# A change to a kernel

A Trainium2 kernel in raw Bass. Each change is traced through the code before it is run; then its result is given, and at the end why.

## The inputs

From the reference program:

~~~python
kernel_name = 'mk_perceiver_d2_seqx_r2_81bd69'
~~~

The reference program's inputs, by name, type and shape:

~~~text
x: float32 [4, 128, 512]
ctx_1024: float32 [4, 2048, 512]
mask_BxS2_bk0: bool [4, 2048]
L0_xattn_Wq: float32 [512, 512]
L0_xattn_bq: float32 [512]
L0_xattn_Wk: float32 [512, 512]
L0_xattn_bk: float32 [512]
L0_xattn_Wv: float32 [512, 512]
L0_xattn_bv: float32 [512]
L0_xattn_Wo: float32 [512, 512]
L0_xattn_bo: float32 [512]
L0_attn_mask: bool [1024, 1024]
L0_attn_Wq: float32 [512, 512]
L0_attn_bq: float32 [512]
L0_attn_Wk: float32 [512, 512]
L0_attn_bk: float32 [512]
L0_attn_Wv: float32 [512, 512]
L0_attn_bv: float32 [512]
L0_attn_Wo: float32 [512, 512]
L0_attn_bo: float32 [512]
L0_ffn_clip_x: float32 [1]
L0_ffn_clip_down: float32 [1]
L0_ffn_w_gate: float32 [1408, 512]
L0_ffn_w_up: float32 [1408, 512]
L0_ffn_w_down: float32 [512, 1408]
L1_xattn_ln_x_g: float32 [512]
L1_xattn_ln_x_b: float32 [512]
L1_xattn_ln_l_g: float32 [512]
L1_xattn_ln_l_b: float32 [512]
L1_xattn_Wq: float32 [512, 1024]
L1_xattn_Wkv: float32 [512, 2048]
L1_xattn_Wout: float32 [1024, 512]
L1_xattn_ln_o_g: float32 [512]
L1_xattn_ln_o_b: float32 [512]
L1_attn_W_qkv: float32 [1536, 512]
L1_attn_b_qkv: float32 [1536]
L1_ffn_w1: float32 [512, 2048]
L1_ffn_b1: float32 [2048]
L1_ffn_w2: float32 [2048, 512]
L1_ffn_b2: float32 [512]
~~~

## The kernel

This version passes the check below. Parts that the changes do not touch are left out, as marked.

~~~python
from contextlib import ExitStack
import concourse.bass as bass
from concourse import mybir
P = 128
B = 4
D = 512
KT = D // P
SKV = 2048
CH = 512
NCH = B * SKV // CH
H = 16
F0 = 1408
# ... lines 13 to 15 left out
BANK = 512
EPS = 1e-5
X_SCALE = 16.0
W_SCALE = 64.0
UNSCALE = 1.0 / (X_SCALE * W_SCALE)
# ... lines 21 to 25 left out
F16 = mybir.dt.float16
# ... lines 27 to 33 left out
def at_least(c, n):
    return c >= n if isinstance(c, int) else True
def before_last(c, n):
    return c + n < NCH if isinstance(c, int) else True
def batch_of(c):
    return c // (SKV // CH)
# ... lines 40 to 42 left out
    def sb(self, name, shape, dt=F32):
        return self.ctx.enter_context(self.nc.sbuf_tensor(f"{self.prefix}_{name}", shape, dt))
    def sem(self, name):
        SPENT.append(self.nc.alloc_semaphore(f"{self.prefix}_{name}"))
        return SPENT[-1]
# ... lines 48 to 52 left out
def layer_norm(nc, g, name, src, z, zT=None, affine=None, loads=()):
    with ExitStack() as ctx:
# ... lines 55 to 60 left out
        with nc.Block() as block:
            @block.sync
            def _(sp):
                load(sp, loads)
# ... lines 65 to 89 left out
            def _(act):
                act.wait_ge(var_done, 1)
                nc.scalar.activation(std[:], veps[:], ACT.Sqrt).then_inc(std_done, 1)
                if zT is not None:
                    for k in (0, 1):
# ... lines 95 to 97 left out
                        else:
                            nc.scalar.activation(zT[:, k, :], g.PS[:, k, :], ACT.Identity,
                                                 bias=affine[1][:, k:k + 1], scale=affine[0][:, k:k + 1])\
# ... lines 101 to 112 left out
    for dst, src, sem in loads:
        sp.dma_start(dst, src).then_inc(sem, 16)
def transpose_rows(nc, g, name, src, dst, tiles):
    with ExitStack() as ctx:
        m = Memory(nc, ctx, name)
        turned, copied_a, copied_v = m.sem("turned"), m.sem("copied_a"), m.sem("copied_v")
        with nc.Block() as block:
            @block.tensor
            def _(pe):
                for k in range(tiles):
                    for b in range(B):
                        t = nc.tensor.transpose(g.PS[:, k, b * P:(b + 1) * P],
                                                src[:, b, k * P:(k + 1) * P], g.ident[:])
                    t.then_inc(turned, 1)
            @block.scalar
            def _(act):
                for k in range(0, tiles, 2):
                    act.wait_ge(turned, k + 1)
                    nc.scalar.copy(dst[:, k, :], g.PS[:, k, :]).then_inc(copied_a, 1)
            @block.vector
            def _(dve):
                for k in range(1, tiles, 2):
                    dve.wait_ge(turned, k + 1)
                    nc.vector.tensor_copy(dst[:, k, :], g.PS[:, k, :]).then_inc(copied_v, 1)
def add_product(nc, g, name, a, w, bias, loaded):
    with ExitStack() as ctx:
# ... lines 139 to 142 left out
        with nc.Block() as block:
            @block.tensor
            def _(pe):
# ... lines 146 to 150 left out
                pe.wait_ge(loaded, 32)
# ... lines 152 to 159 left out
            def _(act):
                for k in (0, 2):
                    act.wait_ge(turned, k + 1)
                    nc.scalar.copy(aT[:, k, :], g.PS[:, k, :]).then_inc(copied_a, 1)
            @block.vector
            def _(dve):
# ... lines 166 to 168 left out
                dve.wait_ge(loaded, 32)
                for b in range(B):
                    nc.vector.tensor_tensor(g.x[:, b, :], g.x[:, b, :], bias[:], ALU.add).then_inc(based, 1)
# ... lines 172 to 174 left out
                    nc.vector.tensor_tensor(g.x[:, b, :], g.PS[:, 4 + b, :], g.x[:, b, :], ALU.add)\
                        .then_inc(added, 1)
def context_attention_0(nc, g, d):
# ... lines 178 to 213 stand in the diff
                    pe.wait_ge(loaded, 48)
                    for f in range(KT):
                        for k in range(KT):
# ... lines 217 to 222 stand in the diff
                        act.wait_ge(w_in[i], 16)
                        nc.scalar.activation(hi[:], w_raw[:, i, :], ACT.Copy, scale=W_SCALE).then_inc(w_hi_done, 1)
                    act.wait_ge(scaled, 1)
                    for f in range(KT):
# ... lines 227 to 239 stand in the diff
                    nc.vector.tensor_scalar(bqs[:], bq[:], DH ** -0.5, None, ALU.mult).then_inc(scaled, 1)
                    for i, (hi, lo) in enumerate(((wk_hi, wk_lo), (wv_hi, wv_lo))):
                        dve.wait_ge(w_hi_done, i + 1)
# ... lines 243 to 449 stand in the diff
                        for i, j in ((0, 0), (0, 1), (1, 0)):
                            for k in range(KT):
                                x = (c_hi, c_lo)[j][e]
                                if n < 4:
                                    mm = nc.tensor.matmul(out, wk[i][:, k, n * P:(n + 1) * P], x[:, k, :],
                                                          start=(step == 0), stop=(step == 11))
                                else:
                                    t = n - 4
                                    mm = nc.tensor.matmul(out, x[:, k, t * P:(t + 1) * P], wv[i][:, k, :],
# ... lines 459 to 484 stand in the diff
                                mm = nc.tensor.matmul(out, p[:, u % 4, h * P:(h + 1) * P],
                                                      v[e][:, t, 8 * half + h, :],
                                                      start=(u < 2 and h == 0 and step == 0),
                                                      stop=(u >= 6 and h == 7 and step == 2),
# ... lines 489 to 509 stand in the diff
            wo, bo, out_loaded = s.sb("wo", [P, KT, D]), s.sb("bo", [P, D]), s.sem("out_loaded")
            rec, bv = s.sb("rec", [P, B, H]), s.sb("bv", [P, D])
            loaded, rec_done, mul_done, a_done = s.sem("loaded"), s.sem("rec_done"), s.sem("mul_done"), s.sem("a_done")
            with nc.Block() as block:
                @block.sync
                def _(sp):
                    load(sp, [(bv[:], d["L0x_bv"].broadcast_to([P, D]), loaded),
                              (wo[:].rearrange("p k n -> p (k n)"), d["L0x_woT"], out_loaded),
                              (bo[:], d["L0x_bo"].broadcast_to([P, D]), out_loaded)])
                @block.vector
                def _(dve):
                    nc.vector.reciprocal(rec[:], acc[:, :, :, W - 1]).then_inc(rec_done, 1)
# ... lines 522 to 526 left out
                    dve.wait_ge(loaded, 16)
# ... lines 528 to 531 left out
def linear_attention_0(nc, g, d):
    DH, HG, W = D // H, 4, 33
    with ExitStack() as ctx:
# ... lines 535 to 538 left out
        with ExitStack() as sub:
# ... lines 540 to 542 left out
            bias, bv = s.sb("bias", [P, 2, KT]), s.sb("bv", [P, D])
            ex, pos = s.sb("ex", [P, 2 * KT, D]), s.sb("pos", [P, 2 * KT, D])
            w_in = [s.sem(f"w_in{i}") for i in range(3)]
            product, neg_done, exp_done, pos_done, phi_done = s.sem("product"), s.sem("neg_done"), s.sem("exp_done"), s.sem("pos_done"), s.sem("phi_done")
            cleared, v_done = s.sem("cleared"), s.sem("v_done")
# ... lines 548 to 555 left out
                def _(sp):
                    load(sp, [(g.gate_raw[:], d["w_gate"], g.gate_in)])
                @block.gpsimd
                def _(pool):
                    nc.gpsimd.memset(q[:], 0.0).then_inc(cleared, 1)
                    nc.gpsimd.memset(v[:, :, :, W - 1:W], 1.0).then_inc(cleared, 1)
# ... lines 562 to 578 left out
                def _(act):
                    for n in range(2 * KT):
                        act.wait_ge(neg_done, n + 1)
                        nc.scalar.activation(ex[:, n, :], ex[:, n, :], ACT.Exp).then_inc(exp_done, 1)
# ... lines 583 to 617 left out
        with ExitStack() as sub:
# ... lines 619 to 621 left out
            tri_in, scores, masked = s.sem("tri_in"), s.sem("scores"), s.sem("masked")
            outputs, den_done, rec_done, a_done = s.sem("outputs"), s.sem("den_done"), s.sem("rec_done"), s.sem("a_done")
# ... lines 624 to 627 left out
                def _(sp):
                    load(sp, [(tri[:], d["tri"], tri_in),
                              (wo[:].rearrange("p k n -> p (k n)"), d["L0a_woT"], out_loaded),
                              (bo[:], d["L0a_bo"].broadcast_to([P, D]), out_loaded)])
# ... lines 632 to 693 left out
        before = {"w_gate": 0, "w_up": FT0, "w_down": 2 * FT0}
        with nc.Block() as block:
            @block.sync
            def _(sp):
                sp.wait_ge(int_done, before["w_up"])
                sp.dma_start(raw[0][:], d["w_down"]).then_inc(loaded[0], 16)
                load(sp, loads)
# ... lines 701 to 763 left out
        scaled, w_hi_done, w_lo_done = m.sem("scaled"), m.sem("w_hi_done"), m.sem("w_lo_done")
# ... lines 765 to 780 left out
        clip_in, clip_exp, step, top_done, all_done = m.sem("clip_in"), m.sem("clip_exp"), m.sem("step"), m.sem("top_done"), m.sem("all_done")
        zq_done, turned, copied_a, copied_v = m.sem("zq_done"), m.sem("turned"), m.sem("copied_a"), m.sem("copied_v")
        gates, ups, sil_done, h_done, hmax_done = m.sem("gates"), m.sem("ups"), m.sem("sil_done"), m.sem("h_done"), m.sem("hmax_done")
        ones_set, diag_done, spread, spread_out = m.sem("ones_set"), m.sem("diag_done"), m.sem("spread"), m.sem("spread_out")
# ... lines 785 to 789 left out
            def _(sp):
                sp.dma_start(clip[:, 0:1], d["clip_x"].broadcast_to([P, 1])).then_inc(clip_in, 16)
                sp.dma_start(clip[:, 1:2], d["clip_down"].broadcast_to([P, 1])).then_inc(clip_in, 16)
# ... lines 793 to 921 left out
def context_attention_1(nc, g, d):
    HF, DH, W = 2, 64, 65
    FT = H // HF
    NT = CH // P
    UNITS = 16
    GQ = 4
    RING, S0, O0 = 3, 3, 5
# ... lines 929 to 942 left out
        q_hi, q_lo = m_.sb("q_hi", [P, B, FT, HF * P], F16), m_.sb("q_lo", [P, B, FT, HF * P], F16)
        acc, top = m_.sb("acc", [P, B, H, W]), m_.sb("top", [P, B, H])
# ... lines 945 to 957 left out
                loaded, made = s2.sem("loaded"), s2.sem("made")
# ... lines 959 to 976 left out
            qf = s.sb("qf", [P, FT, D])
            product, q_done = s.sem("product"), s.sem("q_done")
            cleared, hi_done, lo_done, x_hi_done, x_lo_done = (s.sem("cleared"), s.sem("hi_done"), s.sem("lo_done"),
                                                              s.sem("x_hi_done"), s.sem("x_lo_done"))
            with nc.Block() as block:
                @block.gpsimd
                def _(pool):
                    nc.gpsimd.memset(q_hi[:], 0.0).then_inc(cleared, 1)
                    nc.gpsimd.memset(q_lo[:], 0.0).then_inc(cleared, 1)
                    nc.gpsimd.tensor_scalar(x_hi[1][:], lT[:], X_SCALE, 0.0, ALU.mult, ALU.add).then_inc(x_hi_done, 1)
# ... lines 987 to 1040 left out
            cf = s.sb("cf", [P, NT, D])
# ... lines 1042 to 1049 left out
            p_hi, p_lo = s.sb("p_hi", [P, 4, BANK], F16), s.sb("p_lo", [P, 4, BANK], F16)
# ... lines 1051 to 1076 left out
            loaded, mask_in = s.sem("loaded"), [s.sem("mask_in0"), s.sem("mask_in1")]
            with ExitStack() as sub2:
                s2 = Memory(nc, sub2, "a1s")
                k_product, k_hi_done, k_lo_done = s2.sem("k_product"), s2.sem("k_hi_done"), s2.sem("k_lo_done")
                v_product, v_hi_done, v_lo_done = s2.sem("v_product"), s2.sem("v_hi_done"), s2.sem("v_lo_done")
                ones_set, plain, ctop_done, topb_done, top_done = (s2.sem("ones_set"), s2.sem("plain"), s2.sem("ctop_done"),
                                                                   s2.sem("topb_done"), s2.sem("top_done"))
                diag_done, scores, exp_done = s2.sem("diag_done"), s2.sem("scores"), s2.sem("exp_done")
                p_hi_done, p_lo_done, outputs, acc_done = (s2.sem("p_hi_done"), s2.sem("p_lo_done"), s2.sem("outputs"),
                                                          s2.sem("acc_done"))
                with nc.Block() as block:
                    @block.sync
                    def _(sp):
                        load(sp, [(cf[:].rearrange("p t n -> p (t n)"), d["ctx"][0], loaded),
                                  (mask8[0][:], d["maskrow"][0].broadcast_to([P, CH]), mask_in[0])])
# ... lines 1092 to 1218 left out
            k_product, k_hi_done, k_lo_done = s.sem("k_product"), s.sem("k_hi_done"), s.sem("k_lo_done")
# ... lines 1220 to 1223 left out
            scores, exp_done, p_hi_done, p_lo_done = s.sem("scores"), s.sem("exp_done"), s.sem("p_hi_done"), s.sem("p_lo_done")
            outputs, scaled, acc_done, passed = s.sem("outputs"), s.sem("scaled"), s.sem("acc_done"), s.sem("passed")
# ... lines 1226 to 1255 left out
                    def gate():
                        pool.sem_inc(passed, 1)
# ... lines 1258 to 1393 left out
                    def context_lo(c, e, k):
                        dve.wait_ge(x_hi_done, 4 * c + k + 1)
                        nc.vector.tensor_tensor(x_lo[e][:, k, :], xf[:, k % 2, :], x_hi[e][:, k, :], ALU.subtract)\
                            .then_inc(x_lo_done, 1)
# ... lines 1398 to 1445 left out
                    def p_low(c, v):
                        dve.wait_ge(p_hi_done, UNITS * c + v + 1)
                        nc.vector.tensor_tensor(p_lo[:, v % 4, :], pf[:, v % 2, :], p_hi[:, v % 4, :], ALU.subtract)\
                            .then_inc(p_lo_done, 1)
# ... lines 1450 to 1603 left out
                def _(sp):
                    sp.dma_start(w[:].rearrange("p k n -> p (k n)"), d["L1x_wo"]).then_inc(w_in, 16)
                    sp.dma_start(go[:], d["L1x_go"].broadcast_to([P, D])).then_inc(w_in, 16)
                    sp.dma_start(bo[:], d["L1x_bo"].broadcast_to([P, D])).then_inc(w_in, 16)
# ... lines 1608 to 1626 left out
                def _(dve):
                    dve.wait_ge(w_in, 48)
                    for b in range(B):
                        nc.vector.tensor_tensor(g.x[:, b, :], g.x[:, b, :], bo[:], ALU.add).then_inc(base_done, 1)
                @block.scalar
                def _(act):
                    for b in range(B):
                        act.wait_ge(product, b + 1)
                        nc.scalar.copy(o[:, b, :], g.PS[:, b, :]).then_inc(o_done, 1)
# ... lines 1636 to 1644 left out
def self_attention_1(nc, g, d):
    DH, HG, W = D // H, 4, 33
# ... lines 1647 to 1719 left out
                def _(act):
                    for f in range(KT):
                        act.wait_ge(turned, f + 1)
                        nc.scalar.activation(qT[:, f, :], g.PS[:, f, :], ACT.Copy, scale=DH ** -0.5).then_inc(q_out, 1)
# ... lines 1724 to 1751 left out
            scores, top_done, less_done, exp_done = (s.sem(n) for n in ("scores", "top_done", "less_done", "exp_done"))
# ... lines 1753 to 1829 left out
def fixed_point_ffn_1(nc, g, d):
    ONE = 256.0
    with ExitStack() as ctx:
# ... lines 1833 to 1852 left out
        outputs, o_done, or_done, x_done = m.sem("outputs"), m.sem("o_done"), m.sem("or_done"), m.sem("x_done")
        with nc.Block() as block:
# ... lines 1855 to 1880 left out
            def _(act):
                act.wait_ge(based, 3)
                def first(f):
# ... lines 1884 to 1886 left out
                    nc.scalar.activation(u[:, f % R, :], g.PS[:, f % 4, :], ACT.Identity, bias=b1s[:, f:f + 1],
                                         scale=ONE).then_inc(u_done, 1)
# ... lines 1889 to 1957 left out
def program(nc, d, out):
    SPENT.clear()
    with ExitStack() as ctx:
# ... lines 1961 to 1963 left out
        g.PS = ctx.enter_context(nc.psum_tensor("PS", [P, 8, BANK], F32))
        loaded, made = m.sem("loaded"), m.sem("made")
        with nc.Block() as block:
            @block.sync
            def _(sp):
                sp.dma_start(g.x[:], d["x"].rearrange("b p n -> p b n")).then_inc(loaded, 16)
                sp.dma_start(g.ident[:], d["ident"]).then_inc(loaded, 16)
                sp.wait_ge(loaded, 32)
            @block.vector
            def _(dve):
                dve.wait_ge(loaded, 32)
                nc.vector.tensor_copy(g.identb[:], g.ident[:]).then_inc(made, 1)
                dve.wait_ge(made, 1)
# ... lines 1977 to 1999 left out
            def _(sp):
                sp.dma_start(out.rearrange("b p n -> p b n"), g.x[:]).then_inc(stored, 16)
                sp.wait_ge(stored, 16)
def laid_out(inputs):
    import numpy as np
    a = {k: np.asarray(v) for k, v in inputs.items()}
    def rows(w):
        k = w.shape[0] // P
        return np.ascontiguousarray(w.reshape(k, P, -1).transpose(1, 0, 2).reshape(P, -1))
    def column(v):
# ... lines 2010 to 2015 stand in the diff
    freqs = (1.0 / np.float32(10000.0) ** (np.arange(0, 32, 2, dtype=np.float32) / np.float32(32))).astype(np.float32)
    ang = i.astype(np.float32)[:, None] * freqs[None, :]
    d = {
# ... lines 2019 to 2023 left out
        "ctxT": np.ascontiguousarray(ctx.reshape(NCH, CH, KT, P).transpose(0, 3, 2, 1).reshape(NCH, P, KT * CH)),
        "ctx": np.ascontiguousarray(ctx.reshape(NCH, CH // P, P, D).transpose(0, 2, 1, 3).reshape(NCH, P, KT * CH)),
        "maskrow": np.ascontiguousarray(a["mask_BxS2_bk0"].reshape(NCH, 1, CH)),
# ... lines 2027 to 2033 stand in the diff
        "L0a_bq": column(a["L0_attn_bq"]), "L0a_bk": column(a["L0_attn_bk"]),
        "L0a_bv": row(a["L0_attn_bv"]), "L0a_bo": row(a["L0_attn_bo"]),
# ... lines 2036 to 2061 left out
~~~

## The check

Each version is built for the chip and then run in the instruction-level simulator with its race detector on. The run must end, and the outputs must be finite and agree with the reference within bounds. A version can fail by a data race, a semaphore race, a deadlock, NaN or inf, wrong values, a read of memory that it has not written, or a refusal by the build. The simulator fills memory that was never written with NaN and refuses most reads of bytes that still belong to an earlier tile.

## Change 1, to the kernel above

~~~diff
--- before.py
+++ after.py
@@ -178,36 +178,60 @@
     DH, HG, W = D // H, 4, 33
     UNITS = 8
     S0, J0, O0 = 0, 4, 6
+    ROWS = 3 * DH + 2
+    COPIES = 3 * HG
+    MIN_ON_DVE = (2, 6)
+    LOW_ON_POOL = (3, 7)
     with ExitStack() as ctx:
         m = Memory(nc, ctx, "a0")
-        q_hi, q_lo = m.sb("q_hi", [P, B, KT, HG * P], F16), m.sb("q_lo", [P, B, KT, HG * P], F16)
+        qs = m.sb("qs", [P, HG, KT, D], F16)
         acc = m.sb("acc", [P, B, H, W])
         wk_hi, wk_lo = m.sb("wk_hi", [P, KT * D], F16), m.sb("wk_lo", [P, KT * D], F16)
         wv_hi, wv_lo = m.sb("wv_hi", [P, KT * D], F16), m.sb("wv_lo", [P, KT * D], F16)
-        bk = m.sb("bk", [P, KT])
         wk = [w[:].rearrange("p (k n) -> p k n", k=KT) for w in (wk_hi, wk_lo)]
         wv = [w[:].rearrange("p (k n) -> p k n", k=KT) for w in (wv_hi, wv_lo)]
         cf = [m.sb(f"cf{i}", [P, KT * CH]) for i in range(2)]
         loaded_c = [m.sem("loaded_c0"), m.sem("loaded_c1")]
+        qs_in = m.sem("qs_in")
         with ExitStack() as sub:
             s = Memory(nc, sub, "a0q")
             z, zT = s.sb("z", [P, B, D]), s.sb("zT", [P, KT, D])
             wq, bq, qf = s.sb("wq", [P, KT, D]), s.sb("bq", [P, KT]), s.sb("qf", [P, KT, D])
-            bqs = s.sb("bqs", [P, KT])
+            q_hi, q_lo = s.sb("q_hi", [P, KT, D], F16), s.sb("q_lo", [P, KT, D], F16)
+            bqs, bkm = s.sb("bqs", [P, KT]), s.sb("bkm", [P, KT, HG])
+            cq = s.sb("cq", [HG, KT, D])
+            cq_hi, cq_lo = s.sb("cq_hi", [HG, KT, D], F16), s.sb("cq_lo", [HG, KT, D], F16)
             loaded, product, q_done = s.sem("loaded"), s.sem("product"), s.sem("q_done")
             w_raw, w_in = s.sb("w_raw", [P, 2, KT * D]), [s.sem("w_in0"), s.sem("w_in1")]
             w_hi_done, w_lo_done = s.sem("w_hi_done"), s.sem("w_lo_done")
             layer_norm(nc, g, "a0ln", g.x, z, zT,
                        loads=[(wq[:].rearrange("p k n -> p (k n)"), d["L0x_wqT"], loaded),
-                              (bq[:], d["L0x_bq"], loaded), (bk[:], d["L0x_bk"], loaded)]
+                              (bq[:], d["L0x_bq"], loaded), (bkm[:], d["L0x_bkm"], loaded)]
                        + [(w_raw[:, 0, :], d["L0x_wkT"], w_in[0]), (w_raw[:, 1, :], d["L0x_wvT"], w_in[1])]
                        + [(cf[e][:], d["ctxT"][e], loaded_c[e]) for e in range(2)])
-            cleared, hi_done, lo_done, scaled = s.sem("cleared"), s.sem("hi_done"), s.sem("lo_done"), s.sem("scaled")
+            hi_done, lo_done, scaled = s.sem("hi_done"), s.sem("lo_done"), s.sem("scaled")
+            key_bias, cq_done, cq_hi_done, cq_lo_done = (s.sem("key_bias"), s.sem("cq_done"), s.sem("cq_hi_done"),
+                                                         s.sem("cq_lo_done"))
+            cleared = s.sem("cleared")
             with nc.Block() as block:
+                @block.sync
+                def _(sp):
+                    sp.wait_ge(hi_done, KT)
+                    for j in range(HG):
+                        r = slice(j * DH, (j + 1) * DH)
+                        sp.dma_start(qs[0:DH, j, :, :], q_hi[r, :, :]).then_inc(qs_in, 16)
+                        sp.dma_start(qs[2 * DH:3 * DH, j, :, :], q_hi[r, :, :]).then_inc(qs_in, 16)
+                    sp.wait_ge(lo_done, KT)
+                    for j in range(HG):
+                        sp.dma_start(qs[DH:2 * DH, j, :, :], q_lo[j * DH:(j + 1) * DH, :, :]).then_inc(qs_in, 16)
+                    sp.wait_ge(cq_hi_done, 1)
+                    sp.wait_ge(cq_lo_done, 1)
+                    for j in range(HG):
+                        sp.dma_start(qs[3 * DH:3 * DH + 1, j, :, :], cq_hi[j:j + 1, :, :]).then_inc(qs_in, 16)
+                        sp.dma_start(qs[3 * DH + 1:ROWS, j, :, :], cq_lo[j:j + 1, :, :]).then_inc(qs_in, 16)
+                    sp.wait_ge(qs_in, 16 * 5 * HG)
                 @block.gpsimd
                 def _(pool):
-                    nc.gpsimd.memset(q_hi[:], 0.0).then_inc(cleared, 1)
-                    nc.gpsimd.memset(q_lo[:], 0.0).then_inc(cleared, 1)
                     nc.gpsimd.memset(acc[:], 0.0).then_inc(cleared, 1)
                 @block.tensor
                 def _(pe):
@@ -217,6 +241,10 @@
                             mm = nc.tensor.matmul(g.PS[:, f, :], wq[:, k, f * P:(f + 1) * P], zT[:, k, :],
                                                   start=(k == 0), stop=(k == KT - 1))
                         mm.then_inc(product, 1)
+                    for f in range(KT):
+                        pe.wait_ge(q_done, f + 1)
+                        nc.tensor.matmul(g.PS[0:HG, 4 + f, :], bkm[:, f, :], qf[:, f, :], start=True, stop=True)\
+                            .then_inc(key_bias, 1)
                 @block.scalar
                 def _(act):
                     for i, hi in enumerate((wk_hi, wv_hi)):
@@ -227,13 +255,10 @@
                         act.wait_ge(product, f + 1)
                         nc.scalar.activation(qf[:, f, :], g.PS[:, f, :], ACT.Identity, bias=bqs[:, f:f + 1],
                                              scale=DH ** -0.5).then_inc(q_done, 1)
-                    act.wait_ge(cleared, 2)
-                    act.wait_ge(q_done, KT)
-                    for f in range(KT):
-                        for h in range(HG):
-                            r = slice(h * DH, (h + 1) * DH)
-                            nc.scalar.copy(q_hi[r, :, f, h * P:(h + 1) * P],
-                                           qf[r, f, :].rearrange("p (b n) -> p b n", b=B)).then_inc(hi_done, 1)
+                        act.wait_ge(q_done, f + 1)
+                        nc.scalar.copy(q_hi[:, f, :], qf[:, f, :]).then_inc(hi_done, 1)
+                    act.wait_ge(cq_done, 1)
+                    nc.scalar.copy(cq_hi[:], cq[:]).then_inc(cq_hi_done, 1)
                 @block.vector
                 def _(dve):
                     dve.wait_ge(loaded, 48)
@@ -243,207 +268,229 @@
                         nc.vector.scalar_tensor_tensor(out=lo[:], in0=w_raw[:, i, :], scalar=W_SCALE, in1=hi[:],
                                                        op0=ALU.mult, op1=ALU.subtract).then_inc(w_lo_done, 1)
                     for f in range(KT):
-                        for h in range(HG):
-                            r = slice(h * DH, (h + 1) * DH)
-                            dve.wait_ge(hi_done, f * HG + h + 1)
-                            nc.vector.tensor_tensor(q_lo[r, :, f, h * P:(h + 1) * P],
-                                                    qf[r, f, :].rearrange("p (b n) -> p b n", b=B),
-                                                    q_hi[r, :, f, h * P:(h + 1) * P], ALU.subtract)\
-                                .then_inc(lo_done, 1)
+                        dve.wait_ge(hi_done, f + 1)
+                        nc.vector.tensor_tensor(q_lo[:, f, :], qf[:, f, :], q_hi[:, f, :], ALU.subtract)\
+                            .then_inc(lo_done, 1)
+                    dve.wait_ge(key_bias, KT)
+                    nc.vector.tensor_scalar(cq[:], g.PS[0:HG, 4:8, :], 1.0, None, ALU.add).then_inc(cq_done, 1)
+                    dve.wait_ge(cq_hi_done, 1)
+                    nc.vector.tensor_tensor(cq_lo[:], cq[:], cq_hi[:], ALU.subtract).then_inc(cq_lo_done, 1)
         with ExitStack() as sub:
             s = Memory(nc, sub, "a0c")
             c_hi = [s.sb(f"c_hi{i}", [P, KT, CH], F16) for i in range(2)]
             c_lo = [s.sb(f"c_lo{i}", [P, KT, CH], F16) for i in range(2)]
-            kf = s.sb("kf", [P, KT, CH])
-            k_hi = [s.sb(f"k_hi{i}", [P, KT, CH], F16) for i in range(2)]
-            k_lo = [s.sb(f"k_lo{i}", [P, KT, CH], F16) for i in range(2)]
+            k_hi, k_lo = s.sb("k_hi", [P, KT, CH], F16), s.sb("k_lo", [P, KT, CH], F16)
+            ks = [s.sb(f"ks{i}", [P, HG, KT, CH], F16) for i in range(2)]
             v_hi = [s.sb(f"v_hi{i}", [P, CH // P, H, W], F16) for i in range(2)]
             v_lo = [s.sb(f"v_lo{i}", [P, CH // P, H, W], F16) for i in range(2)]
             r = s.sb("r", [P, 4, 2 * BANK])
             p_hi, p_lo = s.sb("p_hi", [P, 4, 2 * BANK], F16), s.sb("p_lo", [P, 4, 2 * BANK], F16)
             ones_set, c_hi_done, c_lo_done = s.sem("ones_set"), s.sem("c_hi_done"), s.sem("c_lo_done")
             k_product, v_product = s.sem("k_product"), s.sem("v_product")
-            kf_done, k_hi_done, k_lo_done = s.sem("kf_done"), s.sem("k_hi_done"), s.sem("k_lo_done")
+            k_hi_done, k_lo_done, ks_in = s.sem("k_hi_done"), s.sem("k_lo_done"), [s.sem("ks_in0"), s.sem("ks_in1")]
             v_hi_done, v_lo_done = s.sem("v_hi_done"), s.sem("v_lo_done")
             scores, neg_done, ln_done, exp_done = s.sem("scores"), s.sem("neg_done"), s.sem("ln_done"), s.sem("exp_done")
-            p_done, p_hi_done, p_lo_done = s.sem("p_done"), s.sem("p_hi_done"), s.sem("p_lo_done")
-            outputs, acc_done, passed = s.sem("outputs"), s.sem("acc_done"), s.sem("passed")
-            def whole(chunk, eng):
-                chunk(0, 0)
-                chunk(1, 1)
-                with eng.Fori(1, NCH // 2 - 1) as i:
-                    chunk(i * 2, 0)
-                    chunk(i * 2 + 1, 1)
-                chunk(NCH - 2, 0)
-                chunk(NCH - 1, 1)
+            min_done, p_done, p_hi_done = s.sem("min_done"), s.sem("p_done"), s.sem("p_hi_done")
+            low_v, low_p = s.sem("low_v"), s.sem("low_p")
+            outputs, acc_done = s.sem("outputs"), s.sem("acc_done")
+            ON_ACT = [u for u in range(UNITS) if u not in MIN_ON_DVE]
+            LOW_ON_DVE = [u for u in range(UNITS) if u not in LOW_ON_POOL]
+            def place(c, u, units):
+                return len(units) * c + len([x for x in units if x <= u])
+            def low_wait(eng, c, u):
+                if u in LOW_ON_POOL:
+                    eng.wait_ge(low_p, place(c, u, LOW_ON_POOL))
+                else:
+                    eng.wait_ge(low_v, place(c, u, LOW_ON_DVE))
+            def before(c, u, n):
+                i = UNITS * c + u - n
+                return (i // UNITS, i % UNITS) if i >= 0 else None
             def bank_pair(u):
                 s0 = S0 + 2 * (u % 2)
                 return g.PS[:, s0:s0 + 2, :].rearrange("p a n -> p (a n)")
             with nc.Block() as block:
                 @block.sync
                 def _(sp):
-                    def load_context(c, e):
-                        if not at_least(c, 2):
-                            return
-                        sp.wait_ge(c_lo_done, KT * (c - 1))
-                        sp.dma_start(cf[e][:], d["ctxT"][c] if isinstance(c, int)
-                                     else d["ctxT"][bass.ds(c, 1)].rearrange("a p n -> (a p) n"))\
-                            .then_inc(loaded_c[e], 16)
-                    whole(load_context, sp)
+                    def stack_keys(c):
+                        e = c % 2
+                        if c >= 2:
+                            sp.wait_ge(scores, UNITS * (c - 1))
+                        sp.wait_ge(k_hi_done, KT * (c + 1))
+                        for j in range(HG):
+                            rows = slice(j * DH, (j + 1) * DH)
+                            sp.dma_start(ks[e][0:DH, j, :, :], k_hi[rows, :, :]).then_inc(ks_in[e], 16)
+                            sp.dma_start(ks[e][DH:2 * DH, j, :, :], k_hi[rows, :, :]).then_inc(ks_in[e], 16)
+                        sp.wait_ge(k_lo_done, KT * (c + 1))
+                        for j in range(HG):
+                            sp.dma_start(ks[e][2 * DH:3 * DH, j, :, :], k_lo[j * DH:(j + 1) * DH, :, :])\
+                                .then_inc(ks_in[e], 16)
+                    stack_keys(0)
+                    for c in range(1, NCH):
+                        if c + 1 < NCH:
+                            sp.wait_ge(c_lo_done, KT * c)
+                            sp.dma_start(cf[(c + 1) % 2][:], d["ctxT"][c + 1]).then_inc(loaded_c[(c + 1) % 2], 16)
+                        stack_keys(c)
                 @block.gpsimd
                 def _(pool):
-                    def gate():
-                        pool.sem_inc(passed, 1)
-                    def context_hi(c, e, k):
+                    def context_hi(c, k):
+                        e = c % 2
                         pool.wait_ge(loaded_c[e], 16 * (c // 2 + 1))
-                        if at_least(c, 2):
+                        if c >= 2:
                             pool.wait_ge(v_product, 4 * (c - 1))
-                        gate()
                         nc.gpsimd.tensor_scalar(c_hi[e][:, k, :], cf[e][:, k * CH:(k + 1) * CH], X_SCALE, 0.0,
                                                 ALU.mult, ALU.add).then_inc(c_hi_done, 1)
-                    def key_hi(c, e, f):
-                        pool.wait_ge(kf_done, 4 * c + f + 1)
-                        if at_least(c, 2):
-                            pool.wait_ge(scores, UNITS * (c - 1))
-                        gate()
-                        nc.gpsimd.tensor_scalar(k_hi[e][:, f, :], kf[:, f, :], 1.0, 0.0, ALU.mult, ALU.add)\
-                            .then_inc(k_hi_done, 1)
+                    def p_high(c, u):
+                        pool.wait_ge(p_done, UNITS * c + u + 1)
+                        if before(c, u, 4):
+                            pool.wait_ge(outputs, UNITS * c + u - 3)
+                        nc.gpsimd.tensor_scalar(p_hi[:, u % 4, :], r[:, u % 4, :], 1.0, 0.0, ALU.mult, ALU.add)\
+                            .then_inc(p_hi_done, 1)
+                    def p_low(c, u):
+                        pool.wait_ge(p_hi_done, UNITS * c + u + 1)
+                        nc.gpsimd.tensor_tensor(p_lo[:, u % 4, :], r[:, u % 4, :], p_hi[:, u % 4, :], ALU.subtract)\
+                            .then_inc(low_p, 1)
+                    for k in range(KT):
+                        context_hi(0, k)
                     for e in range(2):
                         nc.gpsimd.memset(v_hi[e][:, :, :, W - 1:W], 1.0).then_inc(ones_set, 1)
                         nc.gpsimd.memset(v_lo[e][:, :, :, W - 1:W], 0.0).then_inc(ones_set, 1)
+                    pool.wait_ge(ones_set, 4)
+                    for e in range(2):
+                        nc.gpsimd.memset(ks[e][3 * DH:ROWS, :, :, :], 1.0).then_inc(ones_set, 1)
+                    pool.wait_ge(ones_set, 6)
                     for k in range(KT):
-                        context_hi(0, 0, k)
-                    for f in range(KT):
-                        key_hi(0, 0, f)
-                    for k in range(KT):
-                        context_hi(1, 1, k)
-                    def chunk(c, e):
+                        context_hi(1, k)
+                    for c in range(NCH):
                         for u in range(UNITS):
-                            if before_last(c, 1) and 1 <= u <= KT:
-                                key_hi(c + 1, 1 - e, u - 1)
-                            pool.wait_ge(p_done, UNITS * c + u + 1)
-                            if at_least(c, 1) or u >= 4:
-                                pool.wait_ge(outputs, UNITS * c + u - 3)
-                            gate()
-                            nc.gpsimd.tensor_scalar(p_hi[:, u % 4, :], r[:, u % 4, :], 1.0, 0.0, ALU.mult, ALU.add)\
-                                .then_inc(p_hi_done, 1)
-                            if before_last(c, 2) and 3 <= u < KT + 3:
-                                context_hi(c + 2, e, u - 3)
-                    whole(chunk, pool)
+                            p_high(c, u)
+                            if u in LOW_ON_POOL:
+                                p_low(c, u)
+                            if c + 2 < NCH and 1 <= u < KT + 1:
+                                context_hi(c + 2, u - 1)
                 @block.scalar
                 def _(act):
-                    def key_f32(c, e, f):
-                        act.wait_ge(k_product, 4 * c + f + 1)
-                        if at_least(c, 1):
-                            act.wait_ge(k_hi_done, 4 * (c - 1) + f + 1)
-                            act.wait_ge(k_lo_done, 4 * (c - 1) + f + 1)
-                        nc.scalar.activation(kf[:, f, :], g.PS[:, J0 + f % 2, :], ACT.Identity,
-                                             bias=bk[:, f:f + 1], scale=UNSCALE).then_inc(kf_done, 1)
-                    def value_hi(c, e, t):
+                    def key_hi(c, f):
+                        act.wait_ge(k_product, KT * c + f + 1)
+                        if c >= 1:
+                            act.wait_ge(ks_in[(c - 1) % 2], 16 * COPIES * ((c - 1) // 2 + 1))
+                        nc.scalar.activation(k_hi[:, f, :], g.PS[:, J0 + f % 2, :], ACT.Copy, scale=UNSCALE)\
+                            .then_inc(k_hi_done, 1)
+                    def value_hi(c, t):
                         act.wait_ge(v_product, 4 * c + t + 1)
-                        if at_least(c, 2):
+                        if c >= 2:
                             act.wait_ge(outputs, UNITS * (c - 1))
-                        nc.scalar.activation(v_hi[e][:, t, :, 0:DH], g.PS[:, J0 + t % 2, :], ACT.Copy,
+                        nc.scalar.activation(v_hi[c % 2][:, t, :, 0:DH], g.PS[:, J0 + t % 2, :], ACT.Copy,
                                              scale=UNSCALE).then_inc(v_hi_done, 1)
-                    def evacuate(c, e, n):
-                        key_f32(c, e, n) if n < 4 else value_hi(c, e, n - 4)
+                    def evacuate(c, n):
+                        key_hi(c, n) if n < 4 else value_hi(c, n - 4)
+                    def below_zero(c, u):
+                        if before(c, u, 4):
+                            low_wait(act, *before(c, u, 4))
+                        if u in MIN_ON_DVE:
+                            act.wait_ge(min_done, place(c, u, MIN_ON_DVE))
+                            nc.scalar.activation(r[:, u % 4, :], r[:, u % 4, :], ACT.Ln, scale=-1.0, bias=1.0)\
+                                .then_inc(ln_done, 1)
+                        else:
+                            act.wait_ge(scores, UNITS * c + u + 1)
+                            nc.scalar.activation(r[:, u % 4, :], bank_pair(u), ACT.Relu, scale=-1.0, bias=1.0)\
+                                .then_inc(neg_done, 1)
+                            act.wait_ge(neg_done, place(c, u, ON_ACT))
+                            nc.scalar.activation(r[:, u % 4, :], r[:, u % 4, :], ACT.Ln, bias=1.0)\
+                                .then_inc(ln_done, 1)
+                        act.wait_ge(ln_done, UNITS * c + u + 1)
+                        nc.scalar.activation(r[:, u % 4, :], r[:, u % 4, :], ACT.Exp, scale=-1.0)\
+                            .then_inc(exp_done, 1)
                     nc.scalar.preload_act_table_set(LN_EXP_SET)
                     for n in range(8):
-                        evacuate(0, 0, n)
-                    def chunk(c, e):
+                        evacuate(0, n)
+                    for c in range(NCH):
                         for u in range(UNITS):
-                            if before_last(c, 1) and u >= 1:
-                                evacuate(c + 1, 1 - e, u - 1)
-                            act.wait_ge(scores, UNITS * c + u + 1)
-                            if at_least(c, 1) or u >= 4:
-                                act.wait_ge(p_lo_done, UNITS * c + u - 3)
-                            nc.scalar.activation(r[:, u % 4, :], bank_pair(u), ACT.Relu, scale=-1.0)\
-                                .then_inc(neg_done, 1)
-                            act.wait_ge(neg_done, UNITS * c + u + 1)
-                            nc.scalar.activation(r[:, u % 4, :], r[:, u % 4, :], ACT.Ln, bias=1.0)\
-                                .then_inc(ln_done, 1)
-                            act.wait_ge(ln_done, UNITS * c + u + 1)
-                            nc.scalar.activation(r[:, u % 4, :], r[:, u % 4, :], ACT.Exp, scale=-1.0)\
-                                .then_inc(exp_done, 1)
-                        if before_last(c, 1):
-                            evacuate(c + 1, 1 - e, UNITS - 1)
-                    whole(chunk, act)
+                            if c + 1 < NCH and u >= 1:
+                                evacuate(c + 1, u - 1)
+                            below_zero(c, u)
+                        if c + 1 < NCH:
+                            evacuate(c + 1, UNITS - 1)
                 @block.vector
                 def _(dve):
-                    def context_lo(c, e, k):
+                    def context_lo(c, k):
+                        e = c % 2
                         dve.wait_ge(c_hi_done, KT * c + k + 1)
                         nc.vector.scalar_tensor_tensor(out=c_lo[e][:, k, :], in0=cf[e][:, k * CH:(k + 1) * CH],
                                                        scalar=X_SCALE, in1=c_hi[e][:, k, :],
                                                        op0=ALU.mult, op1=ALU.subtract).then_inc(c_lo_done, 1)
-                    def split_lo(c, e, n):
+                    def split_lo(c, n):
                         if n < 4:
                             dve.wait_ge(k_hi_done, 4 * c + n + 1)
-                            nc.vector.tensor_tensor(k_lo[e][:, n, :], kf[:, n, :], k_hi[e][:, n, :], ALU.subtract)\
-                                .then_inc(k_lo_done, 1)
+                            nc.vector.scalar_tensor_tensor(out=k_lo[:, n, :], in0=g.PS[:, J0 + n % 2, :],
+                                                           scalar=UNSCALE, in1=k_hi[:, n, :], op0=ALU.mult,
+                                                           op1=ALU.subtract).then_inc(k_lo_done, 1)
                         else:
                             t = n - 4
                             dve.wait_ge(v_hi_done, 4 * c + t + 1)
                             nc.vector.scalar_tensor_tensor(
-                                out=v_lo[e][:, t, :, 0:DH],
+                                out=v_lo[c % 2][:, t, :, 0:DH],
                                 in0=g.PS[:, J0 + t % 2, :].rearrange("p (h n) -> p h n", h=H), scalar=UNSCALE,
-                                in1=v_hi[e][:, t, :, 0:DH], op0=ALU.mult, op1=ALU.subtract).then_inc(v_lo_done, 1)
-                    def add_positive(c, u):
+                                in1=v_hi[c % 2][:, t, :, 0:DH], op0=ALU.mult, op1=ALU.subtract).then_inc(v_lo_done, 1)
+                    def below_zero(c, u):
+                        if u in MIN_ON_DVE:
+                            dve.wait_ge(scores, UNITS * c + u + 1)
+                            if before(c, u, 4):
+                                low_wait(dve, *before(c, u, 4))
+                            nc.vector.tensor_scalar(r[:, u % 4, :], bank_pair(u), -1.0, 0.0, ALU.add, ALU.min)\
+                                .then_inc(min_done, 1)
+                    def larger(c, u):
                         dve.wait_ge(exp_done, UNITS * c + u + 1)
-                        nc.vector.scalar_tensor_tensor(out=r[:, u % 4, :], in0=bank_pair(u), scalar=0.0,
-                                                       in1=r[:, u % 4, :], op0=ALU.max, op1=ALU.add)\
+                        nc.vector.tensor_tensor(r[:, u % 4, :], bank_pair(u), r[:, u % 4, :], ALU.max)\
                             .then_inc(p_done, 1)
                     def p_low(c, u):
+                        if u in LOW_ON_POOL:
+                            return
                         dve.wait_ge(p_hi_done, UNITS * c + u + 1)
                         nc.vector.tensor_tensor(p_lo[:, u % 4, :], r[:, u % 4, :], p_hi[:, u % 4, :], ALU.subtract)\
-                            .then_inc(p_lo_done, 1)
+                            .then_inc(low_v, 1)
                     def accumulate(c):
                         for half in range(2):
                             dve.wait_ge(outputs, UNITS * c + 7 + half)
-                            a = acc[:, bass.ds(batch_of(c), 1), 8 * half:8 * half + 8, :]\
-                                .rearrange("p a h n -> p (a h n)")
+                            a = acc[:, c // 4, 8 * half:8 * half + 8, :].rearrange("p h n -> p (h n)")
                             nc.vector.tensor_tensor(a, g.PS[:, O0 + half, 0:8 * W], a, ALU.add)\
                                 .then_inc(acc_done, 1)
                     for k in range(KT):
-                        context_lo(0, 0, k)
+                        context_lo(0, k)
                     for n in range(8):
-                        split_lo(0, 0, n)
+                        split_lo(0, n)
                     for k in range(KT):
-                        context_lo(1, 1, k)
-                    def chunk(c, e):
+                        context_lo(1, k)
+                    for c in range(NCH):
                         for u in range(UNITS):
-                            if u >= 1:
-                                add_positive(c, u - 1)
-                            elif at_least(c, 1):
-                                add_positive(c - 1, UNITS - 1)
-                            if before_last(c, 1) and u >= 1:
-                                split_lo(c + 1, 1 - e, u - 1)
-                            if u >= 2:
-                                p_low(c, u - 2)
-                            elif at_least(c, 1):
-                                p_low(c - 1, UNITS - 2 + u)
-                            if u == 2 and at_least(c, 1):
+                            below_zero(c, u)
+                            if before(c, u, 1):
+                                larger(*before(c, u, 1))
+                            if c + 1 < NCH and u >= 1:
+                                split_lo(c + 1, u - 1)
+                            if before(c, u, 2):
+                                p_low(*before(c, u, 2))
+                            if u == 2 and c >= 1:
                                 accumulate(c - 1)
-                            if before_last(c, 2) and u >= 4:
-                                context_lo(c + 2, e, u - 4)
-                        if before_last(c, 1):
-                            split_lo(c + 1, 1 - e, UNITS - 1)
-                    whole(chunk, dve)
-                    add_positive(NCH - 1, UNITS - 1)
+                            if c + 2 < NCH and u >= 4:
+                                context_lo(c + 2, u - 4)
+                        if c + 1 < NCH:
+                            split_lo(c + 1, UNITS - 1)
+                    larger(NCH - 1, UNITS - 1)
                     p_low(NCH - 1, UNITS - 2)
                     p_low(NCH - 1, UNITS - 1)
                     accumulate(NCH - 1)
                 @block.tensor
                 def _(pe):
-                    def project(c, e, n):
+                    def project(c, n):
+                        e = c % 2
                         if n == 0:
                             pe.wait_ge(c_lo_done, KT * (c + 1))
-                        if n == 0 and at_least(c, 1):
-                            pe.wait_ge(v_lo_done, 4 * c - 1)
-                        if n == 1 and at_least(c, 1):
-                            pe.wait_ge(v_lo_done, 4 * c)
-                        if 2 <= n <= 5:
-                            pe.wait_ge(kf_done, 4 * c + n - 1)
-                        if n >= 6:
+                        if n < 2:
+                            if c >= 1:
+                                pe.wait_ge(v_lo_done, 4 * c - 1 + n)
+                        elif n < 6:
+                            pe.wait_ge(k_lo_done, 4 * c + n - 1)
+                        else:
                             pe.wait_ge(v_lo_done, 4 * c + n - 5)
                         out = g.PS[:, J0 + n % 2, :]
                         step = 0
@@ -459,26 +506,26 @@
                                                           start=(step == 0), stop=(step == 11))
                                 step += 1
                         mm.then_inc(k_product if n < 4 else v_product, 1)
-                    def score(c, e, u):
+                    def score(c, u):
+                        e, b = c % 2, c // 4
                         if u == 0:
-                            pe.wait_ge(k_lo_done, 4 * c + 4)
-                        if at_least(c, 1) or u >= 2:
+                            pe.wait_ge(ks_in[e], 16 * COPIES * (c // 2 + 1))
+                        if before(c, u, 2):
                             pe.wait_ge(p_done, UNITS * c + u - 1)
                         t, half = u // 2, u % 2
-                        for f in (2 * half, 2 * half + 1):
-                            out = g.PS[:, S0 + 2 * (u % 2) + f % 2, :]
-                            for step, (k, q) in enumerate(((k_hi, q_hi), (k_hi, q_lo), (k_lo, q_hi))):
-                                qb = q[:, bass.ds(batch_of(c), 1), f, :].rearrange("p a n -> p (a n)")
-                                mm = nc.tensor.matmul(out, k[e][:, f, t * P:(t + 1) * P], qb,
-                                                      start=(step == 0), stop=(step == 2))
+                        for i in range(8):
+                            f, j = 2 * half + i // HG, i % HG
+                            mm = nc.tensor.matmul(g.PS[:, S0 + 2 * (u % 2) + i // HG, j * P:(j + 1) * P],
+                                                  ks[e][0:ROWS, j, f, t * P:(t + 1) * P],
+                                                  qs[0:ROWS, j, f, b * P:(b + 1) * P], start=True, stop=True)
                         mm.then_inc(scores, 1)
-                    def output(c, e, u):
-                        t, half = u // 2, u % 2
+                    def output(c, u):
+                        e, t, half = c % 2, u // 2, u % 2
                         if u == 0:
                             pe.wait_ge(v_lo_done, 4 * c + 4)
-                        if u < 2 and at_least(c, 1):
+                        if u < 2 and c >= 1:
                             pe.wait_ge(acc_done, 2 * (c - 1) + half + 1)
-                        pe.wait_ge(p_lo_done, UNITS * c + u + 1)
+                        low_wait(pe, c, u)
                         for h in range(8):
                             out = g.PS[:, O0 + half, h * W:(h + 1) * W]
                             for step, (p, v) in enumerate(((p_hi, v_hi), (p_lo, v_hi), (p_hi, v_lo))):
@@ -489,21 +536,18 @@
                                                       skip_group_check=True)
                         mm.then_inc(outputs, 1)
                     LAG = 3
-                    pe.wait_ge(ones_set, 4)
+                    pe.wait_ge(ones_set, 6)
                     for n in range(8):
-                        project(0, 0, n)
-                    def chunk(c, e):
+                        project(0, n)
+                    for c in range(NCH):
                         for u in range(UNITS):
-                            score(c, e, u)
-                            if before_last(c, 1):
-                                project(c + 1, 1 - e, u)
-                            if u >= LAG:
-                                output(c, e, u - LAG)
-                            elif at_least(c, 1):
-                                output(c - 1, 1 - e, UNITS - LAG + u)
-                    whole(chunk, pe)
+                            score(c, u)
+                            if c + 1 < NCH:
+                                project(c + 1, u)
+                            if before(c, u, LAG):
+                                output(*before(c, u, LAG))
                     for u in range(UNITS - LAG, UNITS):
-                        output(NCH - 1, 1, u)
+                        output(NCH - 1, u)
         with ExitStack() as sub:
             s = Memory(nc, sub, "a0o")
             a = s.sb("a", [P, B, D])
@@ -2010,6 +2054,12 @@
         return np.ascontiguousarray(v.reshape(-1, P).T)
     def row(v):
         return np.ascontiguousarray(v.reshape(1, -1))
+    def masked_column(v):
+        m = np.zeros((P, KT, H // KT), v.dtype)
+        for j in range(H // KT):
+            rows = slice(j * (D // H), (j + 1) * (D // H))
+            m[rows, :, j] = v.reshape(KT, P).T[rows]
+        return m
     ctx = a["ctx_1024"]
     i = np.arange(P)
     half = 16
@@ -2027,7 +2077,7 @@
         "maskcol": np.ascontiguousarray(a["mask_BxS2_bk0"].reshape(NCH * CH // P, P).T),
         "L0x_wqT": rows(a["L0_xattn_Wq"].T), "L0x_wkT": rows(a["L0_xattn_Wk"].T),
         "L0x_wvT": rows(a["L0_xattn_Wv"].T), "L0x_woT": rows(a["L0_xattn_Wo"].T),
-        "L0x_bq": column(a["L0_xattn_bq"]), "L0x_bk": column(a["L0_xattn_bk"]),
+        "L0x_bq": column(a["L0_xattn_bq"]), "L0x_bkm": masked_column(a["L0_xattn_bk"]),
         "L0x_bv": row(a["L0_xattn_bv"]), "L0x_bo": row(a["L0_xattn_bo"]),
         "L0a_wqT": rows(a["L0_attn_Wq"].T), "L0a_wkT": rows(a["L0_attn_Wk"].T),
         "L0a_wvT": rows(a["L0_attn_Wv"].T), "L0a_woT": rows(a["L0_attn_Wo"].T),
~~~

### Trace

1. Hunks in order.
- Constants: `ROWS` = 98, `COPIES` = 12, `MIN_ON_DVE` (2, 6), `LOW_ON_POOL` (3, 7).
- Outer buffers: `q_hi`, `q_lo`, `bk` leave; `qs` and `qs_in` arrive.
- Query phase: compact `q_hi`/`q_lo`, `bkm`, `cq*`, four new semaphores, 20 SP DMAs into `qs`, four matmuls into PS banks 4..7 partitions 0..3.
- Context phase: `kf` and the second k buffers leave; `ks[2]`, `ks_in[2]`, `min_done`, `low_v`, `low_p` arrive; `Fori` is unrolled; SP stacks keys; PE scores use one matmul per head.
- Host: `masked_column`, `L0x_bkm`.

2. Space. Outer buffers lose 2 x 16384 and 16 bytes, and gain 16384. The context phase loses `kf` 8192 and two of the four k buffers (8192), and gains `ks` 2 x 16384, so +16384. The context peak is slightly lower than before. Query phase: outer 57600 plus about 73.8 KB, below the context phase's 57600 + 107008. No space fault.

3. Key bias. `bkm[:, f, :]` is [128, 4], with column j nonzero only in rows 32j..32j+31. The matmul with `qf[:, f, :]` gives q·bk of head 4f+j at partition j of bank 4+f. PE waited `loaded` 48 (three loads) and `q_done` f+1. DVE waits `key_bias` 4 before reading `g.PS[0:HG, 4:8, :]`; ACT reads only banks 0..3 here. The VectorE read has one PSUM input and an SBUF output, which is legal. `cq_lo` comes after `cq_hi_done`, which came after `cq_done`, so the same-engine read of `cq` is ordered.

4. Stacking `qs`. Rows 0..31 and 64..95 take `q_hi`, rows 32..63 take `q_lo`, and rows 96 and 97 take `cq_hi`, `cq_lo`. SP waits `hi_done` 4, `lo_done` 4, then both cq semaphores. DMAs number 8 + 4 + 8 = 20, and `16 * 5 * HG` = 320 is their whole total. Twenty DMAs share one semaphore; could a wait pass early? The only wait is for the full total, so every byte has landed. The dropped `cleared` wait went with the zeroed blocks that no longer exist; `acc` is cleared in this block and first used by DVE in the next.

5. Values. ks rows are k_hi, k_hi, k_lo, ones, ones. The product is k_hi·q_hi + k_hi·q_lo + k_lo·q_hi + cq, with cq = q·bk + 1, so PS holds s+1. The old result was max(s,0) + 1/(1+relu(-s)). On ACT, relu(1-z) = relu(-s), then ln(1+.), then exp(-.) gives 1/(1+relu(-s)). For s >= 0, max(s+1, 1) = s+1. For s < 0, (1+s)(1-s) <= 1, so the reciprocal wins. The DVE route has min(z-1,0) = -relu(-s), and `Ln, scale=-1.0, bias=1.0` gives the same logarithm. Column block j of bank f%2 is head 4f+j, matching `h*P` in output. Batch c//4 picks columns b*128 of `qs`, the order of `zT`.

6. Are all 98 rows of `ks` written before PE reads? DMAs write 0..95; pool memsets `ks[e][3 * DH:ROWS]` at start partition 96, disjoint from them. PE waits `ones_set` 6 (four v memsets, two ks memsets) and `ks_in[e]`. Yes.

7. `ks_in` counts. Chunk 0: 12 DMAs give 192, and PE waits 16*12*1. Chunk 2: 384; chunk 14: 192*8 = 1536. Can chunk c+2's increments meet chunk c's wait? SP's `stack_keys(c+2)` waits `scores` 8(c+1), after PE passed its wait, and `k_hi_done` 4(c+3), after ACT passed its waits in `key_hi(c+1, f)`. The two sets never mix.

8. Reuse of the single `k_hi`, `k_lo`. `key_hi(c, f)` waits for all 12 copies of chunk c-1, and those include the `k_lo` copies, issued after `k_lo_done` 4c. So DVE's reads of `k_hi` are over too. DVE's `k_lo` write waits `k_hi_done` 4c+n+1, which comes after that ACT wait. `ks[e]` is rewritten only after `scores` 8(c-1), the end of chunk c-2. All closed.

9. PSUM J banks. project n=0 waits `v_lo_done` 4c-1 (t=2, bank 4); n=1 waits 4c; n=2..5 wait `k_lo_done` 4c+n-1, e.g. n=4 waits 4c+3 for f=2, bank 4; n=6 waits 4c+1 of v. The low part follows ACT's high part on each bank, so neither reader meets PE, nor each other.

10. S banks and r slots. PE score u waits p_done 8c+u-1, i.e. unit u-2 finished. For units 2 and 6, DVE takes the min, ACT touches only r, and DVE reads PSUM again after `exp_done`. For the units other than 2 and 6 ACT reads first, then DVE. Slot u%4 is reused after `low_wait` of u-4: c=1,u=2 waits unit (0,6), place = 6 in `low_v` ([0,1,2,4,5,6]); c=1,u=3 waits (0,7), `low_p` 2. `min_done` at c=1,u=6 is 4; `neg_done` at c=15,u=7 is 96. Increments come in the same order. Pool's low part waits its own `p_hi_done`, which covers the Q7 warning in the Trainium skill's GPSIMD Engine Reference. `p_hi` reuse waits `outputs` of u-4, and `p_lo` follows `p_hi_done`.

11. Does DVE waiting for `scores` at u=2 or u=6 before `larger(u-1)` deadlock? score(6) needs p_done of unit 4, issued in DVE trip 5. Before it PE runs project(c+1,5), needing `split_lo(c+1,3)` from trip 4, and output(2), needing the low part from trip 4. At u=2, project(c+1,1) needs v_lo of chunk c, done in the previous trip. `accumulate(c-1)` at u=2 needs output(c-1,7), issued after score(c,2) and project(c+1,2); that project needs `split_lo(c+1,0)` from trip 1, and its `low_p` needs `larger(c-1,7)` from trip 0. No cycle.

12. SP order. First `stack_keys(0)`, then `c_lo_done` 4 and the load of chunk 2 into `cf[0]`. Pool's `context_hi(2,0)` waits `loaded_c[0]` 32 at c=0,u=1; SP needs only prologue results by then. Middle, c=8: `c_lo_done` 32 frees `cf[1]` (chunk 7) for chunk 9, while pool read it before `c_hi_done`. `stack_keys(8)` waits `scores` 56, chunks 0..6. Last, c=15: no load, then the stack needs `k_hi_done` 64, reached in chunk 14. `context_hi(c+2)` waits `v_product` 4(c+1), already produced in chunk c-1.

13. O banks: output(c,0) and output(c,1) wait `acc_done` 2(c-1)+half+1; DVE reads bank 6 after `outputs` 8(c-1)+7 while PE fills bank 7. The tail runs units 5, 6, 7, with DVE's `larger`, two `p_low` and `accumulate`. Each has its producer.

14. Semaphores grow by 1 + 4 + 2 = 7. The lines that release `SPENT` are left out, so the total cannot be formed.

15. No fault follows from the printed lines. The riskiest new access is ACT overwriting the single `k_hi` while cross-partition DMAs read it; `act.wait_ge(ks_in[(c - 1) % 2], 16 * COPIES * ((c - 1) // 2 + 1))` closes it with the full total. The forecast is a pass, the remaining doubt being the unseen semaphore total.

Verdict before the run: it passes the check (chance of passing: 84 in 100).

### Result

The version passed the check. It also gave the right result on a Trainium2 chip.

## Why change 1 passed

A near version failed with a data race:

~~~text
RaceCondition: Serialization hazard (Pool instruction with Q7 core 6 writing SBUF partitions 96-111 then Pool instruction with Q7 core 0 writing SBUF partitions 96-111): the earlier instruction is Pool instruction #14 and engine Pool is only synchronized with Pool instructions through #5 when the current instruction issues; two Q7 cores both reading, or both writing, the same 16 SBUF partitions at the same time can corrupt data and hang the Pool engine (seen on trn2 hardware). Make the Pool engine wait for the earlier instruction's completion before it issues the current one.
Earlier instruction:
[cut]
~~~

From that version to this one:

~~~diff
--- before.py
+++ after.py
@@ -355,6 +355,8 @@
                         nc.gpsimd.memset(v_hi[e][:, :, :, W - 1:W], 1.0).then_inc(ones_set, 1)
                         nc.gpsimd.memset(v_lo[e][:, :, :, W - 1:W], 0.0).then_inc(ones_set, 1)
+                    pool.wait_ge(ones_set, 4)
                     for e in range(2):
                         nc.gpsimd.memset(ks[e][3 * DH:ROWS, :, :, :], 1.0).then_inc(ones_set, 1)
+                    pool.wait_ge(ones_set, 6)
                     for k in range(KT):
                         context_hi(1, k)
@@ -364,6 +366,6 @@
                             if u in LOW_ON_POOL:
                                 p_low(c, u)
-                            if c + 2 < NCH and 4 <= u < KT + 4:
-                                context_hi(c + 2, u - 4)
+                            if c + 2 < NCH and 1 <= u < KT + 1:
+                                context_hi(c + 2, u - 1)
                 @block.scalar
                 def _(act):
~~~

The place that could most easily break is Pool's prologue. `context_hi`, the v memsets and the later tiles start at partition 0, so Q7 core 6 serves partitions 96-111. The new `nc.gpsimd.memset(ks[e][3 * DH:ROWS, :, :, :], 1.0)` starts at partition 96, so core 0 writes partitions 96 and 97. The buffers differ, yet two cores then write in the same 16 partitions.

The deciding rule is in the near version's message: two cores both reading, or both writing, the same 16 partitions at once can corrupt data and hang Pool. The Trainium skill's GPSIMD Engine Reference adds that consecutive Pool instructions are no barrier between cores.

`pool.wait_ge(ones_set, 4)` holds the ks memsets until all four v memsets have completed on every core. `pool.wait_ge(ones_set, 6)` does the same between the ks memsets and `context_hi(1, k)`. The near version lacked both waits. It also issued `context_hi(c + 2, ...)` at u = 4 to 7 instead of 1 to 4; those tiles start at partition 0 in either place, so that move does not bear on this fault. Its message names core 6 and then core 0 writing 96-111, so the pair is likely the last v memset and the first ks memset; the instruction text is cut. No run with only one of the two waits is shown, so the message bears out the first wait directly and the second by the same rule.

The data hand-overs elsewhere hold as well: full totals on `qs_in` and `ks_in`, and `k_lo_done` before the projection banks are reused.

The trace in hindsight. The forecast was right. Steps 4, 7, 8 and 9 support it for the DMA totals and the projection banks, but the fault of the near version lies outside them. The account has a gap: step 6 checked that the ks memset rows are disjoint from the DMA rows and that PE waits for both, and step 10 applied the Q7 warning only to Pool's low part. Neither compared the start-96 memsets with their start-0 neighbours on Pool, so the two `ones_set` waits on Pool went unexplained. Step 14 rested on left-out lines for the semaphore total; the pass settles that the build accepts it.

To carry over. When a change adds a Pool instruction whose operand starts at a partition other than its neighbours' start, work out which Q7 core serves each 16 partitions on both sides, and look for a completion wait before it and after it, even when the buffers are different.
